# A change to a kernel

A Trainium2 kernel in raw Bass. Each change is traced through the code before it is run; then its result is given, and at the end why.

## The inputs

From the reference program:

~~~python
kernel_name = 'mk_gnn_resnorm_d2_gnn_r8_24da74'
~~~

The reference program's inputs, by name, type and shape:

~~~text
x: float32 [6250, 128]
src: int32 [206250]
dst: int32 [206250]
edge_type_5: int32 [206250]
node_type_3: int32 [6250]
L0_gnn_W1l: float32 [128, 128]
L0_gnn_b1l: float32 [128]
L0_gnn_W1r: float32 [128, 128]
L0_gnn_W2l: float32 [128, 128]
L0_gnn_b2l: float32 [128]
L0_gnn_W2r: float32 [128, 128]
L1_gnn_node_emb: float32 [3, 128]
L1_gnn_W1: float32 [5, 256, 256]
L1_gnn_root1: float32 [256, 256]
L1_gnn_b1: float32 [256]
L1_gnn_W2: float32 [5, 256, 128]
L1_gnn_root2: float32 [256, 128]
L1_gnn_b2: float32 [128]
L1_gnn_W3: float32 [5, 128, 128]
L1_gnn_root3: float32 [128, 128]
L1_gnn_b3: float32 [128]
~~~

## The kernel

This version passes the check below. Parts that the changes do not touch are left out, as marked.

~~~python
from contextlib import ExitStack
import concourse.bass as bass
from concourse import mybir
P = 128
N_NODES = 6250
N_EDGES = 206250
FEAT = 128
WIDE = 256
RELATIONS = 5
NODE_TYPES = 3
EPS = 1e-5
NODE_TILES = -(-N_NODES // P)
# ... lines 13 to 31 left out
PAIR_COLS = 2 * PLANES
REL_COLS = 2 * NODE_TILES * RELATIONS
EXACT = 16
CHUNK_TILES = 3
CHUNK = CHUNK_TILES * P
CHUNKS = -(-NODE_TILES // CHUNK_TILES)
UNIT = 8
BATCH = 4
# ... lines 40 to 45 left out
GROUP_COLS = SPREAD * RELATIONS
WINDOW_TILES = 2
WINDOW = WINDOW_TILES * P
RING = 2 * WINDOW
MESSAGES = 6
ROW = PIECES * FEAT
# ... lines 52 to 57 left out
DENSE_PAIRS = CHUNKS_DENSE * CHUNK // 2
# ... lines 59 to 62 left out
STAGE_PAIRS = STAGE_NODES // 2
# ... lines 64 to 66 left out
COUPLES = DENSE_PAIRS // 2
STAGE_COUPLES = STAGE_PAIRS // 2
EMB_ROWS = (RELATIONS + 1) * NODE_TYPES
SLICE_TILES = (25, 24)
SLICES = len(SLICE_TILES)
SLICE_FIRST = [sum(SLICE_TILES[:n]) for n in range(SLICES)]
SLICE_RING = 3
PIECE_TILES = 7
PIECE_BLOCKS = NODE_TILES // PIECE_TILES
PIECE_RING = PIECE_BLOCKS + 1
# ... lines 77 to 83 left out
        self.tiles = NODE_TILES - CHUNK_TILES * len(self.chunks)
# ... lines 85 to 135 left out
TASKS_BEFORE = [sum(len(p.tasks) for p in PLANS[:v]) for v in range(CONVS + 1)]
# ... lines 137 to 139 left out
def resnorm_gnn(nc, a, out):
# ... lines 141 to 161 left out
    GATHERED = [table_1, table_2.rearrange("n (r f) -> (n r) f", r=RELATIONS), table_3]
    ROWS = [TYPED_ROW, ROW, ROW]
# ... lines 164 to 170 stand in the diff
            size = SIZE[dt]
            for n in shape[1:]:
# ... lines 173 to 182 left out
        (iota16, iota_q, iota_rd, ident, ident16, ones16, ones_row, w_T, bias, eps, j_col, j_real, lane, base_i, bad_i, type_hot, stats, moments, rstd, tile_at, tile_i, row_at, emb_T, last_pair, last_f, within, flags, found, crowd), const_end = lay(
            CONST, ("iota16", [P, P], f16), ("iota_q", [P, REAL_COLS], f16), ("iota_rd", [P, 2 * RELATIONS], f16), ("ident", [P, P], f32),
            ("ident16", [P, P], f16), ("ones16", [P, P], bf16), ("ones_row", [1, P], f32), ("w_T", [P, 4, P], f32), ("bias", [P, 6], f32),
# ... lines 186 to 237 left out
        (w1, w1_root, w2, w2_root, emb_1, emb_root, src_rows, group_code), weights_end = lay(
            X1, ("w1", [P, RELATIONS, WIDE], f32), ("w1_root", [P, WIDE], f32), ("w2", [P, 2, RELATIONS * FEAT], f32), ("w2_root", [P, 2, FEAT], f32),
            ("emb_1", [EMB_AT + EMB_ROWS, RELATIONS * WIDE], f32), ("emb_root", [NODE_TYPES, WIDE], f32),
            ("src_rows", [P, EDGE_TILES], i32), ("group_code", [P, EDGE_TILES, 2], f16))
# ... lines 242 to 248 left out
        (inverse, h_wide), _ = lay(FIN, ("inverse", [P, 2, WINDOW * RELATIONS], f32), ("h_wide", [P, 2, CHUNK], f32))
        (sums, scaled, rest_w, messages, group_hot, root_part), all_end = lay(
            A0, ("sums", [P, RING_COLS], f32), ("scaled", [P, RELATIONS, WINDOW], f32), ("rest_w", [P, RELATIONS * FEAT], f32),
            ("messages", [P, MESSAGES, GROUP, TYPED_ROW], bf16), ("group_hot", [P, MESSAGES, GROUP, GROUP_COLS], bf16), ("root_part", [P, NODES_PADDED], f32))
# ... lines 253 to 255 left out
        (lo_dense_hot, rel_hot, iota_rel, stage), stage_end = lay(
            types_end, ("lo_dense_hot", [P, 2, BATCH, P], bf16), ("rel_hot", [P, 2, BATCH, REL_COLS], bf16), ("iota_rel", [P, REL_COLS], f16),
            ("stage", [P, 2, RELATIONS * NODE_TILES, STAGE_NODES], f8))
        (lo_dense,), lo_dense_end = lay(weights_end, ("lo_dense", [P, DENSE_PAIRS], f32))
        (rel_dense,), rel_dense_end = lay(CODES + NODES_PADDED * 4, ("rel_dense", [P, DENSE_PAIRS], f32))
        (iota_rel_i,), iota_rel_end = lay(types_end + 2048, ("iota_rel_i", [P, REL_COLS], i32))
# ... lines 262 to 293 left out
        FILLS = [("w", 0, 4)] + [(what, b, min(4, EDGE_BLOCKS - b)) for what in ("dst", "typ", "src") for b in range(0, EDGE_BLOCKS, 4)] + [("types", 0, 1)]
        TILE_FILLS = len(FILLS) - 2
        FILL_BANKS = [1, 2, 3]
        COUNT_BANK_P, TYPES_BANK = 0, 7
        bases_at = bank[TYPES_BANK][:, 64:64 + GROUPS]
        CODE_BANKS = [5, 6, 4]
# ... lines 300 to 370 left out
        def prep_scalar(act):
# ... lines 372 to 376 left out
            def keep(n):
                what, b, count = FILLS[n]
# ... lines 379 to 402 left out
            def keep_span(s):
                cols = slice(s * SPAN, min((s + 1) * SPAN, PAIRS))
                width = cols.stop - cols.start
# ... lines 406 to 414 left out
            def keep_rel(s):
                act.wait_ge(rel_turned, s - FIRST_DENSE_SPAN + 1)
                cols, first = SPAN_PAIRS[s], max(0, FIRST_DENSE_PAIR - s * SPAN)
                width = cols.stop - cols.start
# ... lines 419 to 422 left out
        def prep_tensor(pe):
            pe.wait_ge(consts_made, 1)
            pe.wait_ge(w_in, 64)
            def fill(n):
                what, b, count = FILLS[n]
# ... lines 428 to 430 left out
                for m in range(count):
                    if what == "w":
                        mm = pe.transpose(to[:, m * P:(m + 1) * P], w_raw[:, m, :], ident[:, :])
                    elif what == "types":
                        mm = pe.transpose(to[:, 0:NODE_TILES], types_i[:, :].bitcast(f32), ident[0:NODE_TILES, 0:NODE_TILES])
                    else:
                        mm = pe.transpose(to[:, m * P:(m + 1) * P], {"dst": dst_f, "typ": typ_f, "src": src_f}[what][:, b + m, :], ident[:, :])
# ... lines 438 to 441 left out
            for b in range(PAIR_BLOCKS):
                pairs = slice(b * P, min((b + 1) * P, PAIRS))
                for e in range(EDGE_BLOCKS):
                    mm = pe.matmul(bank[COUNT_BANK_P][0:pairs.stop - pairs.start, b:b + 1], passed[:, e, pairs], ones16[:, 0:1],
# ... lines 446 to 454 left out
            def turn_span(s):
# ... lines 456 to 460 left out
                for n, codes in enumerate([lo16, q16, rd16]):
                    for b in range(SPAN_BLOCKS):
                        cols = min(P, PAIRS - (s * SPAN_BLOCKS + b) * P)
                        to = bank[CODE_BANKS[n]][:, b * P // 2:(b * P + cols) // 2].bitcast(f16)
                        mm = pe.transpose(to, codes[0:cols, b, :], ident16[0:cols, 0:cols])
                    mm.then_inc(span_psum, 1)
            def turn_rel(s):
                pe.wait_ge(span_kept, 3 * s + 3)
                for b in range(SPAN_BLOCKS):
                    first = (s * SPAN_BLOCKS + b) * P
                    if first >= FIRST_DENSE_PAIR:
                        cols = min(P, PAIRS - first)
                        mm = pe.transpose(bank[CODE_BANKS[0]][:, b * P // 2:(b * P + cols) // 2].bitcast(f16), rel16[0:cols, b, :], ident16[0:cols, 0:cols])
# ... lines 474 to 603 left out
        high_made, rest_made, middle_made, low_made = sem("high_made"), sem("rest_made"), sem("middle_made"), sem("low_made")
        X1_SPLITS, ROW_SPLITS, H2_SPLITS = CHUNKS, 2 * CHUNKS, 2 * CHUNKS + NODE_TILES
# ... lines 606 to 617 left out
        HALF = [c % 2 for c in range(CHUNKS)]
# ... lines 619 to 624 left out
        BUILD_BANKS, SUM_BANKS, FIN_BANKS = (0, 1, 2, 3), (4, 5), (6, 7)
        COUNT_COLS = slice(BATCH * PAIR_COLS, BATCH * PAIR_COLS + UNIT * 2 * RELATIONS)
# ... lines 627 to 829 left out
        def sage_scalar(act, keep_span, keep_rel):
            def evict(n):
                c, at_batch, i = n // (TICKS * 2), n % (TICKS * 2), n // 2
                act.wait_ge(batch_psum, n + 1)
                if at_batch == 0:
                    if c == 1:
                        act.wait_ge(spilled, 48)
                        act.wait_ge(flags_made, 1)
                    if c >= 2:
                        act.wait_ge(chunk_summed, c - 1)
                        act.wait_ge(crowd_checked, c - 1)
                        act.wait_ge(adjacency_out[HALF[c]], 16 * (c // 2))
                if n % 2 == 1:
                    u = i - units_before(c)
                    g, m = groups_before(c) + u // COUNT_UNITS, u % COUNT_UNITS
                    if m == 0 and g >= 2:
                        act.wait_ge(degrees_made, g - 1)
                        act.wait_ge(counts_out[g % 2], 16 * (g // 2))
                    width = UNIT * 2 * RELATIONS
                    act.copy(count_row[:, g % 2, m * width:(m + 1) * width], bank[BUILD_BANKS[n % 4]][:, COUNT_COLS]).then_inc(counts_kept, 1)
                pairs = bank[BUILD_BANKS[n % 4]][:, 0:BATCH * PAIR_COLS].rearrange("p (m h d) -> p h m d", m=BATCH, d=2)
                to = adjacency[HALF[c]][:, :, at_batch * BATCH * 2:(at_batch + 1) * BATCH * 2].rearrange("p h (m d) -> p h m d", d=2)
                act.copy(to, pairs).then_inc(evicted, 1)
# ... lines 853 to 914 left out
        def sage_vector(vec, span_codes, flags_of_slots, types_of_nodes):
# ... lines 916 to 931 left out
            def degrees(s, n):
                g = groups_before(s) + n
                units = min(COUNT_UNITS, units_of(s) - n * COUNT_UNITS)
                nodes = units * UNIT * 2
# ... lines 936 to 948 left out
            def finish(k, tick):
# ... lines 950 to 981 left out
                else:
# ... lines 983 to 1010 left out
                    if tick == 17:
                        vec.wait_ge(middle_made, X1_SPLITS + seen + 1)
                        vec.wait_ge(rest_made, X1_SPLITS + seen + 1)
                        vec.tensor_tensor(rows[:, :, 2 * P:3 * P], by_tile(rest), rows[:, :, P:2 * P], ALU.subtract).then_inc(low_made, 1)
# ... lines 1015 to 1062 left out
        wide_made, root_psum, root_kept, table_psum = sem("wide_made"), sem("root_psum"), sem("root_kept"), sem("table_psum")
        rows_out = [sem(f"rows_out{n}") for n in range(2)]
        h2_summed, h2_made, h2_turned = sem("h2_summed"), sem("h2_made"), sem("h2_turned")
        h2_out = [sem(f"h2_out{n}") for n in range(2)]
        last_sum, last_turned, out_stored = sem("last_sum"), sem("last_turned"), sem("out_stored")
# ... lines 1068 to 1081 stand in the diff
        assert REL_TICK + REL_BATCHES + 2 < PLANS[0].groups and BATCH == 4
        couple_at = lambda half: half - 2 * (REL_TICK + 1)
# ... lines 1084 to 1088 left out
        ring_window = lambda v, w: slice(w % 2 * WINDOW * RELATIONS, (w % 2 * WINDOW + window_cols(v, w)) * RELATIONS)
        window_cols = lambda v, w: min(WINDOW_TILES, PLANS[v].tiles - w * WINDOW_TILES) * P
        SPILL = slice(RING * RELATIONS, RING_COLS)
        conv_of = lambda i: max(v for v in range(CONVS) if GROUPS_BEFORE[v] <= i)
        marks_of = lambda v, j: TASKS_BEFORE[v] * SLICES + j + 1
        def conv_sync(sp):
            def load_inverse(v, w):
# ... lines 1096 to 1099 left out
                first = w * WINDOW * RELATIONS
                sp.dma_start(inverse[:, f % 2, 0:cols], inverse_d[0:1, first:first + cols].broadcast_to([P, cols])).then_inc(inverse_in[f % 2], 16)
                if v == 0:
                    nodes = min(window_cols(v, w), N_NODES - w * WINDOW)
                    if w >= 2:
                        sp.wait_ge(nodes_spread, w - 1)
                    nodes_in = a["node_type_3"][w * WINDOW:w * WINDOW + nodes].rearrange("(o n) -> o n", o=1)
                    sp.dma_start(types_in[:, w % 2, 0:nodes], nodes_in.broadcast_to([NODE_TYPES, nodes])).then_inc(types_window_in[w % 2], 16)
            def load_slice(v, j):
                J = TASKS_BEFORE[v] * SLICES + j
                (c, r), n = PLANS[v].tasks[j // SLICES], j % SLICES
# ... lines 1111 to 1115 left out
                sp.dma_start(slices[:, J % SLICE_RING, 0:SLICE_TILES[n] * CHUNK].bitcast(bf16), relations_d[c, :, r, cols]).then_inc(slice_in[J % 2], 16)
            def load_block(v, m):
                M = BLOCKS_BEFORE[v] + m
# ... lines 1119 to 1123 left out
                nodes = slice(b * PIECE_TILES * P, (b + 1) * PIECE_TILES * P)
                rows = table_2[nodes, r * ROW:(r + 1) * ROW] if v == 1 else table_3[nodes, :]
                sp.dma_start(pieces[M % PIECE_RING][:, :, :], rows.rearrange("(t p) f -> p t f", p=P)).then_inc(piece_in[M % 3], 16)
            def load_inverse_of(v, k):
                K = TASKS_BEFORE[v] + k
                c, r = PLANS[v].tasks[k]
                if K >= 2:
                    sp.wait_ge(dense_kept, K - 1)
                first = (DENSE_FIRST + c * CHUNK_TILES) * P
                sp.dma_start(inverse_of[:, K % 2, :], inverse_of_d[r:r + 1, first:first + CHUNK].broadcast_to([P, CHUNK])).then_inc(inverse_of_in[K % 2], 16)
# ... lines 1134 to 1151 left out
            for w in range(WINDOWS_1):
                first = w * WINDOW
# ... lines 1154 to 1159 left out
                for t in range(PLANS[0].tiles_of(w)):
                    n = w * WINDOW_TILES + t
                    sp.wait_ge(low_made, ROW_SPLITS + n + 1)
                    sp.dma_start(table_2[first + t * P:first + (t + 1) * P, :], table_rows[:, n % 2, :]).then_inc(rows_out[n % 2], 16)
                if w + 2 < WINDOWS_1:
# ... lines 1165 to 1171 stand in the diff
                    for j in range(2):
                        load_slice(1, j)
# ... lines 1174 to 1220 left out
                            load_x1(i)
            sp.wait_ge(out_stored, 16 * OUTS)
# ... lines 1223 to 1229 stand in the diff
                elif v == 1:
                    pool.wait_ge(rel_rows_in, 16)
# ... lines 1232 to 1245 left out
        def conv_tensor(pe):
            def group(v, g):
# ... lines 1248 to 1253 left out
                for t in range(GROUP):
                    for piece in range(PIECES):
                        mm = pe.matmul(to[:, 0:GROUP_COLS], messages[:, i % MESSAGES, t, piece * P:(piece + 1) * P], group_hot[:, i % MESSAGES, t, :],
                                       start=(t == 0 and piece == 0), stop=(t == GROUP - 1 and piece == PIECES - 1))
                if v == 0:
                    for t in range(GROUP):
                        mm = pe.matmul(to[0:NODE_TYPES, TYPE_COLS:TYPE_COLS + GROUP_COLS], messages[:, i % MESSAGES, t, ROW:ROW + NODE_TYPES], group_hot[:, i % MESSAGES, t, :],
                                       start=(t == 0), stop=(t == GROUP - 1))
                mm.then_inc(group_psum, 1)
            def build(j):
# ... lines 1264 to 1278 stand in the diff
                tile, piece = divmod(at, PIECES)
                K, n = TASKS_BEFORE[v] + k, slice_of(tile)
                J = K * SLICES + n
                within = tile - SLICE_FIRST[n]
                M = BLOCKS_BEFORE[v] + (plan.tasks[k][1] * PIECE_BLOCKS if plan.by_relation else 0) + tile // PIECE_TILES
# ... lines 1284 to 1291 stand in the diff
                    pe.wait_ge(piece_in[M % 3], 16 * (M // 3 + 1))
                slice_of_chunk = slices[:, J % SLICE_RING, 0:SLICE_TILES[n] * CHUNK].rearrange("p (s h) -> p s h", s=CHUNK_STAGES)
                mm = pe.matmul(bank[DENSE_BANKS[K % 2]][:, 0:CHUNK], pieces[M % PIECE_RING][:, tile % PIECE_TILES, piece * P:(piece + 1) * P],
                               slice_of_chunk[:, :, within * STAGE_NODES:(within + 1) * STAGE_NODES], start=(at == 0), stop=(at == TASK_STEPS - 1))
                if within == SLICE_TILES[n] - 1 and piece == PIECES - 1:
                    mm.then_inc(dense_marks, 1)
            def part(k):
                K = TASKS_BEFORE[2] + k
                c, r = PLANS[2].tasks[k]
                pe.wait_ge(dense_kept, K + 1)
                if r == 0 and c < 2:
                    pe.wait_ge(root_kept, WINDOWS_1 + FINS_2)
                elif r == 0:
                    pe.wait_ge(last_sum, PLANS[2].number["chunk", c - 2] + 1)
                pe.matmul(bank[PART_BANKS[c % 2]][:, 0:CHUNK], w3[:, r, :], dense_scaled[:, K % 2, :], start=(r == 0), stop=(r == RELATIONS - 1)).then_inc(part_psum, 1)
            def table(w, t):
# ... lines 1308 to 1317 stand in the diff
                cols = tiles * P
                kind, w = PLANS[v].fins[i]
                nodes = slice(w * WINDOW, w * WINDOW + cols)
                if v == 0:
                    if n == 1:
# ... lines 1323 to 1330 stand in the diff
                                pe.wait_ge(typed_in, 16 * (RELATIONS + 1) * (w + 1))
                                pe.matmul(to[0], emb_all[:, f_cols[0]], typed_all[:, 0:cols], start=False, stop=True)
                            for r in range(RELATIONS):
                                pe.matmul(to[half], w1[:, r, f_cols[half]], scaled[:, r, 0:cols], start=(r == 0), stop=False)
                            pe.matmul(to[half], w1_root[:, f_cols[half]], x1_T[:, nodes], start=False, stop=False)
# ... lines 1336 to 1345 stand in the diff
                elif v == 1:
                    if n == 2:
# ... lines 1348 to 1350 left out
                        pe.wait_ge(rest_made, H2_SPLITS + i)
                        pe.wait_ge(root_kept, WINDOWS_1 + i)
                        for t in range(tiles):
                            pe.transpose(bank[ROOT_BANK][:, t * P:(t + 1) * P], h_wide[:, 1, t * P:(t + 1) * P], ident[:, :])
                        pe.matmul(bank[TABLE_BANKS[0]][:, 0:cols], w3_root[:, :], h_wide[:, 1, 0:cols], start=True, stop=True).then_inc(h2_turned, 1)
                else:
                    if n == 1 and kind == "window":
                        pe.wait_ge(scaled_made, WINDOWS_BEFORE[v] + w + 1)
                        for r in range(RELATIONS):
                            mm = pe.matmul(bank[WIDE_BANK][:, 0:cols], w3[:, r, :], scaled[:, r, 0:cols], start=(r == 0), stop=(r == RELATIONS - 1))
                        mm.then_inc(window_psum, 1)
                    if n == 3:
                        pe.wait_ge(last_sum, i + 1)
                        pe.wait_ge(normed, CHUNKS + i)
                        for t in range(tiles):
                            mm = pe.transpose(bank[ROOT_BANK][:, t * P:(t + 1) * P], h_wide[:, 0, t * P:(t + 1) * P], ident[:, :])
                        mm.then_inc(last_turned, 1)
# ... lines 1368 to 1370 left out
            for v in range(CONVS):
                plan = PLANS[v]
                for half in range(plan.end):
                    if half % 2 == 0 and half < plan.half_ticks:
                        group(v, half // 2)
                    if v == 0:
                        if 0 <= couple_at(half) < COUPLES:
                            build(couple_at(half))
                    if v == 2 and half - 2 in plan.task_end:
                        part(plan.task_end.index(half - 2))
                    if half in plan.step_at:
# ... lines 1382 to 1404 stand in the diff
                    rows = slice(RELATIONS * SLICE_FIRST[n], RELATIONS * (SLICE_FIRST[n] + SLICE_TILES[n]))
                    of_part = stage[:, u % 2, rows, :].rearrange("p (r h) d -> p r (h d)", r=RELATIONS).bitcast(bf16)
                    act.dma_start(relations_d[c, :, :, first // 2:(first + width) // 2], of_part).then_inc(stage_out[u % 2], 16)
            def row_pieces(w, t, step):
                n = w * WINDOW_TILES + t
                rows = table_rows[:, n % 2, :].rearrange("p (r k f) -> p r k f", r=RELATIONS, f=P)
                if step == 0:
                    act.wait_ge(table_psum, n + 1)
# ... lines 1413 to 1419 stand in the diff
                    act.copy(rows[:, :, 1, :], rest_w[:, :].rearrange("p (r f) -> p r f", f=P)).then_inc(middle_made, 1)
            def finish(v, i, n):
# ... lines 1422 to 1424 left out
                nodes = slice(first, first + cols)
                if v == 0:
                    w = i
                    if n == 2:
                        act.wait_ge(window_psum, w + 1)
                        if w:
# ... lines 1431 to 1441 stand in the diff
                    if n == 7 and tiles > 1:
                        row_pieces(w, 1, 0)
                    if n == 9 and tiles > 1:
                        row_pieces(w, 1, 1)
                elif v == 1:
                    rows = h2_rows[:, i % 2, 0:tiles * ROW].rearrange("p (t k f) -> p t k f", t=tiles, f=P)
                    if n == 1:
                        act.wait_ge(h2_summed, i + 1)
                        act.wait_ge(h2_turned, i)
                        act.activation(h_wide[:, 1, 0:cols], h_wide[:, 0, 0:cols], ACT.Relu).then_inc(h2_made, 1)
                    if n == 3:
# ... lines 1453 to 1458 left out
                        act.copy(rows[:, :, 0, :], bank[ROOT_BANK][:, 0:cols].rearrange("p (t f) -> p t f", f=P)).then_inc(high_made, 1)
                        act.activation(root_part[:, nodes], bank[TABLE_BANKS[0]][:, 0:cols], ACT.Identity, bias=bias[:, 5:6]).then_inc(root_kept, 1)
                    if n == 5:
                        act.wait_ge(rest_made, H2_SPLITS + i + 1)
                        act.copy(rows[:, :, 1, :], rest_w[:, 0:cols].rearrange("p (t f) -> p t f", f=P)).then_inc(middle_made, 1)
                    if n == 7:
                        act.wait_ge(low_made, H2_SPLITS + i + 1)
                        act.wait_ge(middle_made, H2_SPLITS + i + 1)
                        act.dma_start(table_3[nodes, :].rearrange("(t p) f -> p t f", p=P), h2_rows[:, i % 2, 0:tiles * ROW].rearrange("p (t f) -> p t f", f=ROW)).then_inc(h2_out[i % 2], 16)
                else:
                    if n == 5:
                        act.wait_ge(variance, CHUNKS + i + 1)
                        act.activation(rstd[:, 0:tiles], moments[:, 0:tiles, 1], ACT.Sqrt, bias=eps[:, 0:1]).then_inc(deviation, 1)
                    if n == 7:
                        act.wait_ge(normed, CHUNKS + i + 1)
                        if i + 1 < FINS_3:
                            act.dma_start(out[nodes, :].rearrange("(t p) f -> p t f", p=P), out_rows[:, 0:tiles, :]).then_inc(out_stored, 16)
# ... lines 1476 to 1479 left out
            for v in range(CONVS):
                plan = PLANS[v]
                for half in range(plan.end):
# ... lines 1483 to 1489 stand in the diff
                        finish(v, *plan.step_at[half])
        def conv_vector(vec):
            step = step_of(vec)
            def onehots(i):
# ... lines 1494 to 1497 left out
                vec.tensor_tensor(group_hot[:, i % MESSAGES, :, :].rearrange("p k (c t) -> p k c t", t=2),
                                  iota16[:, 0:GROUP_COLS].rearrange("p (c t) -> p c t", t=2).unsqueeze(1).broadcast_to(shape),
# ... lines 1500 to 1506 stand in the diff
                op.then_inc(rel_hot_made, 1)
            def add(v, g):
                i = GROUPS_BEFORE[v] + g
                base = vec.value_load(base_i[0:1, g:g + 1], min_val=0, max_val=(RING - 1) * RELATIONS)
# ... lines 1511 to 1513 left out
                from_bank = bank[SUM_BANKS_G[i % 2]]
                if v == 0:
                    vec.tensor_tensor(type_sums[:, ds(base, GROUP_COLS)], type_sums[:, ds(base, GROUP_COLS)], from_bank[0:NODE_TYPES, TYPE_COLS:TYPE_COLS + GROUP_COLS], ALU.add)
                vec.tensor_tensor(sums[:, ds(base, GROUP_COLS)], sums[:, ds(base, GROUP_COLS)], from_bank[:, 0:GROUP_COLS], ALU.add).then_inc(sums_added, 1)
            def dense_out(v, k):
                K = TASKS_BEFORE[v] + k
                c, r = PLANS[v].tasks[k]
                vec.wait_ge(dense_marks, marks_of(v, (k + 1) * SLICES - 1))
                vec.wait_ge(inverse_of_in[K % 2], 16 * (K // 2 + 1))
                if v == 2 and k >= 2:
                    vec.wait_ge(part_psum, k - 1)
                to = relation_acc[:, c, :] if v == 1 and r == 0 else dense_scaled[:, K % 2, :]
                vec.tensor_tensor(to, bank[DENSE_BANKS[K % 2]][:, 0:CHUNK], inverse_of[:, K % 2, :], ALU.mult).then_inc(dense_kept, 1)
                if v == 1 and r:
                    vec.wait_ge(dense_kept, K + 1)
                    step(vec.tensor_tensor(relation_acc[:, c, :], relation_acc[:, c, :], dense_scaled[:, K % 2, :], ALU.add))
# ... lines 1530 to 1560 left out
            def row_pieces(w, t, at_step):
                n = w * WINDOW_TILES + t
                rows = table_rows[:, n % 2, :].rearrange("p (r k f) -> p r k f", r=RELATIONS, f=P)
                if at_step == 0:
                    vec.wait_ge(high_made, ROW_SPLITS + n + 1)
# ... lines 1566 to 1572 stand in the diff
                    vec.tensor_tensor(rows[:, :, 2, :], rest_w[:, :].rearrange("p (r f) -> p r f", f=P), rows[:, :, 1, :], ALU.subtract).then_inc(low_made, 1)
            def finish(v, i, n):
                plan = PLANS[v]
# ... lines 1576 to 1579 left out
                nodes = slice(first, first + cols)
                if v == 0:
                    if n == 0:
                        scale(v, w)
                        vec.wait_ge(types_window_in[w % 2], 16 * (w // 2 + 1))
                        known = min(cols, N_NODES - w * WINDOW)
# ... lines 1586 to 1594 left out
                elif v == 1:
                    rows = h2_rows[:, i % 2, 0:tiles * ROW].rearrange("p (t k f) -> p t k f", t=tiles, f=P)
                    rest_rows = rest_w[:, 0:cols].rearrange("p (t f) -> p t f", f=P)
                    if n == 0:
# ... lines 1599 to 1607 left out
                        vec.tensor_tensor(h_wide[:, 0, 0:cols], summed, root_part[:, nodes], ALU.add).then_inc(h2_summed, 1)
                    if n == 4:
                        vec.wait_ge(high_made, H2_SPLITS + i + 1)
                        vec.wait_ge(low_made, H2_SPLITS + i)
                        vec.tensor_tensor(rest_rows, bank[ROOT_BANK][:, 0:cols].rearrange("p (t f) -> p t f", f=P), rows[:, :, 0, :], ALU.subtract).then_inc(rest_made, 1)
                    if n == 6:
                        vec.wait_ge(middle_made, H2_SPLITS + i + 1)
                        vec.tensor_tensor(rows[:, :, 2, :], rest_rows, rows[:, :, 1, :], ALU.subtract).then_inc(low_made, 1)
                else:
                    if n == 0 and kind == "window":
                        scale(v, w)
                    if n == 2:
                        if kind == "window":
                            vec.wait_ge(window_psum, WINDOWS_1 + w + 1)
                            from_bank = bank[WIDE_BANK]
                        else:
                            vec.wait_ge(part_psum, (w + 1) * RELATIONS)
                            from_bank = bank[PART_BANKS[w % 2]]
# ... lines 1626 to 1630 left out
                        step(vec.tensor_tensor(h_wide[:, 0, 0:cols], from_bank[:, 0:cols], root_part[:, nodes], ALU.add))
                        vec.scalar_tensor_tensor(out=h_wide[:, 0, 0:cols], in0=h_wide[:, 0, 0:cols], scalar=0.0, in1=x1_window[:, i % 2, 0:cols], op0=ALU.max, op1=ALU.add).then_inc(last_sum, 1)
                    if n == 4:
                        vec.wait_ge(last_turned, i + 1)
                        for t in range(tiles):
                            op = vec.bn_stats(stats[:, t, :], bank[ROOT_BANK][:, t * P:(t + 1) * P])
# ... lines 1637 to 1640 left out
                    if n == 6:
# ... lines 1642 to 1646 left out
                        for t in range(tiles):
                            op = vec.tensor_scalar(out_rows[:, t, :], bank[ROOT_BANK][:, t * P:(t + 1) * P], moments[:, t, 0:1], rstd[:, t:t + 1], ALU.subtract, ALU.mult)
                        op.then_inc(normed, 1)
            vec.wait_ge(x1_kept, CHUNKS)
# ... lines 1651 to 1657 stand in the diff
                onehots(i)
            for v in range(CONVS):
                plan = PLANS[v]
# ... lines 1661 to 1668 stand in the diff
                            onehots(i + LEAD)
                        add(v, half // 2)
# ... lines 1671 to 1678 left out
        general_d = lambda name, width=FEAT: dram(name, (NODES_PADDED, width))
# ... lines 1680 to 1708 left out
        before = lambda counts, n: sum(counts[:n])
        GATHERING = [0] + [1] * (len(GENERAL) - 1)
        def general_scalar(act):
# ... lines 1712 to 1718 left out
            def embedded(t, nodes, done):
                act.dma_start(g_type[0:1, 0:nodes], a["node_type_3"][ds(t * P, nodes)].rearrange("(o n) -> o n", o=1)).then_inc(gs_tables, 16)
# ... lines 1721 to 1765 left out
                    act.dma_start(g_in_rows[:, :], p["rows"][ds(t * P, P), :]).then_inc(gs_tile_in, 16)
# ... lines 1767 to 1805 left out
        def general_tensor(pe):
# ... lines 1807 to 1809 left out
            for n, p in enumerate(GENERAL):
# ... lines 1811 to 1820 left out
                with pe.Fori(0, NODE_TILES) as t:
# ... lines 1822 to 1826 left out
                    for o in range(outs):
# ... lines 1828 to 1830 left out
                        mm = pe.matmul(bank[2][:, cols], root[:, cols], g_in_T[:, :], start=False, stop=True)
                    mm.then_inc(gs_psum, 1)
                    if p["last"]:
                        pe.wait_ge(gs_sum, tiles + 1)
                        for o in range(outs):
                            mm = pe.transpose(bank[3][:, o * P:(o + 1) * P], g_sum[:, o, :], ident[:, :])
                        mm.then_inc(gs_back, 1)
        def general_vector(vec):
# ... lines 1839 to 1847 left out
            for n, p in enumerate(GENERAL):
                R = p["relations"]
                base = steps_before(n) + 1
# ... lines 1851 to 1974 left out
~~~

## The check

Each version is built for the chip and then run in the instruction-level simulator with its race detector on. The run must end, and the outputs must be finite and agree with the reference within bounds. A version can fail by a data race, a semaphore race, a deadlock, NaN or inf, wrong values, a read of memory that it has not written, or a refusal by the build. The simulator fills memory that was never written with NaN and refuses most reads of bytes that still belong to an earlier tile.

## Change 1, to the kernel above

~~~diff
--- before.py
+++ after.py
@@ -164,7 +164,10 @@
     ctx = ExitStack()
     with ctx:
         sem = lambda name: ctx.enter_context(nc.semaphore(name))
-        bank = [ctx.enter_context(nc.psum_tensor(f"bank{n}", [P, 512], f32)) for n in range(8)]
+        low_banks = [ctx.enter_context(nc.psum_tensor(f"bank{n}", [P, 512], f32)) for n in range(2)]
+        couple_banks = [ctx.enter_context(nc.psum_tensor(f"couple_bank{n}", [P, 2, 512], f32)) for n in range(2)]
+        high_banks = [ctx.enter_context(nc.psum_tensor(f"bank{n}", [P, 512], f32)) for n in range(6, 8)]
+        bank = low_banks + [pair[:, n, :] for pair in couple_banks for n in range(2)] + high_banks
         SIZE = {f32: 4, i32: 4, bf16: 2, f16: 2, f8: 1}
         FIRST, END = 16512, 229344
         def at(offset, name, shape, dt=f32):
@@ -1068,14 +1071,16 @@
         dense_codes_in, iota_rel_made = sem("dense_codes_in"), sem("iota_rel_made")
         emb_in, typed_in = sem("emb_in"), sem("typed_in")
         rel_hot_made, rel_psum, stage_out = sem("rel_hot_made"), sem("rel_psum"), [sem(f"stage_out{n}") for n in range(2)]
-        rel_evicted = [sem(f"rel_evicted{n}") for n in range(SLICES)]
+        rel_evicted = sem("rel_evicted")
         rel_rows_in, w3_in = sem("rel_rows_in"), sem("w3_in")
         slice_in, piece_in = [sem(f"slice_in{n}") for n in range(2)], [sem(f"piece_in{n}") for n in range(3)]
         dense_marks, dense_kept, part_psum = sem("dense_marks"), sem("dense_kept"), sem("part_psum")
         inverse_of_in, x1_in = [sem(f"inverse_of_in{n}") for n in range(2)], [sem(f"x1_in{n}") for n in range(2)]
         LEAD = 4
         SUM_BANKS_G, DENSE_BANKS, WIDE_BANK, ROOT_BANK, TABLE_BANKS = (0, 1), (2, 3), 4, 5, (6, 7)
-        REL_BANKS, PART_BANKS = DENSE_BANKS, TABLE_BANKS
+        PART_BANKS = TABLE_BANKS
+        WIDE_1, ROOT_1 = bank[6][:, 0:2 * WINDOW], bank[6][:, 0:WINDOW]
+        TABLES_1 = (bank[7][:, 0:3 * P], bank[6][:, WINDOW:WINDOW + 2 * P])
         TYPE_COLS = 128
         FIRST_CUT = 3 * P
         REL_TICK = 2
@@ -1165,7 +1170,7 @@
                     load_inverse(0, w + 2)
                 if w == WINDOWS_1 - 3:
                     sp.wait_ge(rel_hot_made, REL_BATCHES)
-                    sp.wait_ge(rel_psum, COUPLES * SLICES)
+                    sp.wait_ge(rel_psum, COUPLES)
                     sp.dma_start(rel_rows[:, :], row_rel_d[:, 0:GROUP * PLANS[1].groups]).then_inc(rel_rows_in, 16)
                     for n in range(2):
                         sp.wait_ge(stage_out[n], 16 * SLICES * (STAGES // 2))
@@ -1223,7 +1228,10 @@
         def conv_pool(pool):
             for n in range(2):
                 pool.wait_ge(typed_out[n], 16 * len(range(n, CHUNKS, 2)))
-            pool.iota(iota_rel_i[:, :], [[P // 2, RELATIONS], [1, NODE_TILES], [512, 2]], base=0, channel_multiplier=0).then_inc(iota_rel_made, 1)
+            for n in range(SLICES):
+                first, width = 2 * RELATIONS * SLICE_FIRST[n], 2 * RELATIONS * SLICE_TILES[n]
+                pool.iota(iota_rel_i[:, first:first + width], [[P // 2, RELATIONS], [1, SLICE_TILES[n]], [512, 2]],
+                          base=SLICE_FIRST[n], channel_multiplier=0).then_inc(iota_rel_made, 1)
             for v in range(CONVS):
                 if v == 0:
                     pool.wait_ge(rgcn_in, 80)
@@ -1264,15 +1272,11 @@
                 b, m = divmod(2 * j, BATCH)
                 if m == 0:
                     pe.wait_ge(rel_hot_made, b + 1)
-                for n in range(SLICES):
-                    if j:
-                        pe.wait_ge(rel_evicted[n], j)
-                    of_part = slice(2 * SLICE_FIRST[n], 2 * (SLICE_FIRST[n] + SLICE_TILES[n]))
-                    width = 2 * SLICE_TILES[n] * RELATIONS
-                    for q in range(2):
-                        hot = rel_hot[:, b % 2, m + q, :].rearrange("p (r c) -> p r c", r=RELATIONS)[:, :, of_part]
-                        mm = pe.matmul(bank[REL_BANKS[n]][:, q * width:(q + 1) * width], lo_dense_hot[:, b % 2, m + q, :], hot, start=True, stop=True)
-                    mm.then_inc(rel_psum, 1)
+                if j >= 2:
+                    pe.wait_ge(rel_evicted, j - 1)
+                for q in range(2):
+                    mm = pe.matmul(couple_banks[j % 2][:, q, 0:REL_COLS], lo_dense_hot[:, b % 2, m + q, :], rel_hot[:, b % 2, m + q, :], start=True, stop=True)
+                mm.then_inc(rel_psum, 1)
             def dense(v, step):
                 plan = PLANS[v]
                 k, at = divmod(step, TASK_STEPS)
@@ -1284,8 +1288,8 @@
                 if at == 0:
                     if K >= 2:
                         pe.wait_ge(dense_kept, K - 1)
-                    else:
-                        pe.wait_ge(rel_evicted[K], COUPLES)
+                    elif K == 0:
+                        pe.wait_ge(rel_evicted, COUPLES)
                 if within == 0 and piece == 0:
                     pe.wait_ge(slice_in[J % 2], 16 * (J // 2 + 1))
                 if tile % PIECE_TILES == 0 and piece == 0:
@@ -1308,10 +1312,11 @@
                 n = w * WINDOW_TILES + t
                 pe.wait_ge(wide_made, w + 1)
                 pe.wait_ge(rest_made, ROW_SPLITS + n)
+                pe.wait_ge(root_kept, w + 1)
                 nodes = slice(t * P, (t + 1) * P)
                 for b, cols in enumerate((slice(0, FIRST_CUT), slice(FIRST_CUT, RELATIONS * FEAT))):
                     for half in range(2):
-                        mm = pe.matmul(bank[TABLE_BANKS[b]][:, 0:cols.stop - cols.start], h_wide[:, half, nodes], w2[:, half, cols], start=(half == 0), stop=(half == 1))
+                        mm = pe.matmul(TABLES_1[b], h_wide[:, half, nodes], w2[:, half, cols], start=(half == 0), stop=(half == 1))
                 mm.then_inc(table_psum, 1)
             def finish(v, i, n):
                 tiles = PLANS[v].tiles_of(i)
@@ -1323,8 +1328,9 @@
                         pe.wait_ge(scaled_made, w + 1)
                         if w == 0:
                             pe.wait_ge(emb_in, 16 * (RELATIONS + 1))
-                        pe.wait_ge(wide_made, w)
-                        to = [bank[WIDE_BANK][:, half * WINDOW:half * WINDOW + cols] for half in range(2)]
+                        pe.wait_ge(root_kept, w)
+                        pe.wait_ge(rest_made, ROW_SPLITS + w * WINDOW_TILES)
+                        to = [WIDE_1[:, half * WINDOW:half * WINDOW + cols] for half in range(2)]
                         f_cols = [slice(half * P, (half + 1) * P) for half in range(2)]
                         for half in range(2):
                             if half:
@@ -1336,10 +1342,10 @@
                         pe.matmul(to[1], emb_all[:, f_cols[1]], typed_all[:, 0:cols], start=False, stop=True).then_inc(window_psum, 1)
                     if n == 3:
                         pe.wait_ge(wide_made, w + 1)
-                        pe.wait_ge(root_kept, w)
                         for half in range(2):
-                            mm = pe.matmul(bank[ROOT_BANK][:, 0:cols], w2_root[:, half, :], h_wide[:, half, 0:cols], start=(half == 0), stop=(half == 1))
+                            mm = pe.matmul(ROOT_1[:, 0:cols], w2_root[:, half, :], h_wide[:, half, 0:cols], start=(half == 0), stop=(half == 1))
                         mm.then_inc(root_psum, 1)
+                    if n == 4:
                         table(w, 0)
                     if n == 6 and tiles > 1:
                         table(w, 1)
@@ -1382,23 +1388,18 @@
                         finish(v, *plan.step_at[half])
                     for step in plan.steps_at(half):
                         dense(v, step)
-        def evict(engine, n, j):
+        def evict(act, j):
             u, m = divmod(j, STAGE_COUPLES)
-            engine.wait_ge(rel_psum, j * SLICES + n + 1)
+            act.wait_ge(rel_psum, j + 1)
             if m == 0 and u >= 2:
-                engine.wait_ge(stage_out[u % 2], 16 * SLICES * (u // 2))
-            rows = slice(RELATIONS * SLICE_FIRST[n], RELATIONS * (SLICE_FIRST[n] + SLICE_TILES[n]))
-            from_bank = bank[REL_BANKS[n]][:, 0:4 * SLICE_TILES[n] * RELATIONS].rearrange("p (q c d) -> p c q d", q=2, d=2)
-            to = stage[:, u % 2, rows, 4 * m:4 * m + 4].rearrange("p c (q d) -> p c q d", q=2)
-            if n == 0:
-                engine.copy(to, from_bank, saturate=False).then_inc(rel_evicted[n], 1)
-            else:
-                engine.tensor_copy(to, from_bank, saturate=False).then_inc(rel_evicted[n], 1)
+                act.wait_ge(stage_out[u % 2], 16 * SLICES * (u // 2))
+            from_banks = couple_banks[j % 2][:, :, 0:REL_COLS].rearrange("p q (c d) -> p c q d", d=2)
+            to = stage[:, u % 2, :, 4 * m:4 * m + 4].rearrange("p c (q d) -> p c q d", q=2)
+            act.copy(to, from_banks, saturate=False).then_inc(rel_evicted, 1)
         def conv_scalar(act):
             def store_stage(u):
                 c, s = divmod(u, CHUNK_STAGES)
-                for n in range(SLICES):
-                    act.wait_ge(rel_evicted[n], (u + 1) * STAGE_COUPLES)
+                act.wait_ge(rel_evicted, (u + 1) * STAGE_COUPLES)
                 for n in range(SLICES):
                     width = SLICE_TILES[n] * STAGE_NODES
                     first = SLICE_FIRST[n] * CHUNK + s * width
@@ -1413,7 +1414,7 @@
                     if n >= 2:
                         act.wait_ge(rows_out[n % 2], 16 * (n // 2))
                     for b, at_r, count in ((0, 0, 3), (1, 3, 2)):
-                        op = act.copy(rows[:, at_r:at_r + count, 0, :], bank[TABLE_BANKS[b]][:, 0:count * P].rearrange("p (r f) -> p r f", f=P))
+                        op = act.copy(rows[:, at_r:at_r + count, 0, :], TABLES_1[b].rearrange("p (r f) -> p r f", f=P))
                     op.then_inc(high_made, 1)
                 else:
                     act.wait_ge(rest_made, ROW_SPLITS + n + 1)
@@ -1431,11 +1432,11 @@
                             act.wait_ge(root_psum, w)
                             act.wait_ge(table_psum, w * WINDOW_TILES)
                         for half in range(2):
-                            op = act.activation(h_wide[:, half, 0:cols], bank[WIDE_BANK][:, half * WINDOW:half * WINDOW + cols], ACT.Relu, bias=bias[:, 2 + half:3 + half])
+                            op = act.activation(h_wide[:, half, 0:cols], WIDE_1[:, half * WINDOW:half * WINDOW + cols], ACT.Relu, bias=bias[:, 2 + half:3 + half])
                         op.then_inc(wide_made, 1)
                     if n == 4:
                         act.wait_ge(root_psum, w + 1)
-                        act.activation(root_part[:, nodes], bank[ROOT_BANK][:, 0:cols], ACT.Identity, bias=bias[:, 4:5]).then_inc(root_kept, 1)
+                        act.activation(root_part[:, nodes], ROOT_1[:, 0:cols], ACT.Identity, bias=bias[:, 4:5]).then_inc(root_kept, 1)
                         row_pieces(w, 0, 0)
                     if n == 6:
                         row_pieces(w, 0, 1)
@@ -1483,7 +1484,7 @@
                     if v == 0:
                         j = couple_at(half)
                         if 0 <= j < COUPLES:
-                            evict(act, 0, j)
+                            evict(act, j)
                         if j - 3 >= 0 and (j - 3) % STAGE_COUPLES == STAGE_COUPLES - 1 and j - 3 < COUPLES:
                             store_stage((j - 3) // STAGE_COUPLES)
                     if half in plan.step_at:
@@ -1500,7 +1501,7 @@
                                   group_code[:, g * GROUP:(g + 1) * GROUP, :].unsqueeze(2).broadcast_to(shape), ALU.is_equal).then_inc(group_hot_made, 1)
             def dense_onehots(b):
                 if b >= 2:
-                    vec.wait_ge(rel_psum, (b - 1) * SLICES * BATCH // 2)
+                    vec.wait_ge(rel_psum, (b - 1) * BATCH // 2)
                 for m in range(BATCH):
                     vec.tensor_scalar(lo_dense_hot[:, b % 2, m, :], iota16[:, :], lo_dense[:, b * BATCH + m:b * BATCH + m + 1], None, ALU.is_equal)
                     op = vec.tensor_scalar(rel_hot[:, b % 2, m, :], iota_rel[:, :], rel_dense[:, b * BATCH + m:b * BATCH + m + 1], None, ALU.is_equal)
@@ -1566,7 +1567,7 @@
                     vec.wait_ge(low_made, ROW_SPLITS + n)
                     for b, at_r, count in ((0, 0, 3), (1, 3, 2)):
                         op = vec.tensor_tensor(rest_w[:, at_r * P:(at_r + count) * P].rearrange("p (r f) -> p r f", f=P),
-                                               bank[TABLE_BANKS[b]][:, 0:count * P].rearrange("p (r f) -> p r f", f=P), rows[:, at_r:at_r + count, 0, :], ALU.subtract)
+                                               TABLES_1[b].rearrange("p (r f) -> p r f", f=P), rows[:, at_r:at_r + count, 0, :], ALU.subtract)
                     op.then_inc(rest_made, 1)
                 else:
                     vec.wait_ge(middle_made, ROW_SPLITS + n + 1)
@@ -1651,7 +1652,7 @@
             vec.memset(type_sums[:, :], 0.0)
             vec.memset(node_hot[:, :], 0.0)
             step(vec.memset(sums[:, :], 0.0))
-            vec.wait_ge(iota_rel_made, 1)
+            vec.wait_ge(iota_rel_made, SLICES)
             step(vec.tensor_copy(iota_rel[:, :], iota_rel_i[:, :]))
             vec.wait_ge(rgcn_in, 80)
             for i in range(LEAD):
@@ -1661,8 +1662,6 @@
                 if v == 1:
                     vec.wait_ge(table_psum, NODE_TILES)
                 for half in range(plan.end):
-                    if v == 0 and 0 <= couple_at(half - 1) < COUPLES:
-                        evict(vec, 1, couple_at(half - 1))
                     if half % 2 == 0 and half < plan.half_ticks:
                         i = GROUPS_BEFORE[v] + half // 2
                         if i + LEAD < GROUPS_BEFORE[CONVS]:
~~~

### Trace

1. The hunks, in order.
 - PSUM: `bank` becomes two single-bank tensors, two `[P, 2, 512]` pairs as banks 2 to 5, and two single banks 6 and 7.
 - Names: `rel_evicted` becomes one semaphore and `REL_BANKS` goes. `WIDE_1`, `ROOT_1` and `TABLES_1` place conv 0's window results in banks 6 and 7.
 - SP: `rel_psum` target becomes `COUPLES`.
 - Pool: two iotas replace one.
 - PE: `build` writes whole couples. `dense` waits on the single semaphore. `table`, wide and root get new banks and waits, and `table(w, 0)` moves from n=3 to n=4.
 - ACT: `evict` takes whole couples; wide, root and row reads move to the new banks.
 - DVE: it loses its eviction, and the `rel_psum`, `iota_rel_made` and table-bank operands change.

2. PSUM space. Each pair is 2 × 512 × 4 = 4 KiB, two banks. 2 + 4 + 2 = 8 banks, exactly the memory. `pair[:, n, :]` is a `[P, 512]` view, and every printed use slices `bank[n]` again, as the old code already sliced views (`rel_hot[...].rearrange(...)[:, :, of_part]`). Bitcasts such as `bank[CODE_BANKS[n]][:, ...].bitcast(f16)` already acted on a sliced view. This closes.

3. Does the new one-hot order match what the stage expects? Slice 0 has first = 0, width = 2·5·25 = 250, pattern 5 × 25 × 2 = 250. Slice 1 has first = 250, width = 240, pattern 5 × 24 × 2 = 240. The total is 490 = `REL_COLS`. The value at (r, h, d) is 64r + SLICE_FIRST + h + 512d, the same code set as before, permuted. With d innermost, couple column c is r·25 + h in slice 0 and 125 + r·24 + h in slice 1. `store_stage` takes rows 0:125 and 125:245 as `(r h)` with r = 5. The old eviction produced this same row order, since the matmul picked `[r, of_part]`. Values agree.

4. Is the iota handshake complete? Two Pool increments, and DVE waits `iota_rel_made, SLICES` = 2, both the only increments printed. No partial count can satisfy it, and each iota writes disjoint columns. Closed by that wait.

5. Matmul operands in `build`: output `couple_banks[j % 2][:, q, 0:REL_COLS]` is 490 fp32 = 1960 bytes, inside one bank. The Trainium skill's PSUM page limits one matmul output to one 2 KiB bank. q=0 and q=1 go to different banks, so the second start flag clears nothing of the first. Legal.

6. Couple ring. j=0 and j=1 run without a wait, on pairs 0 and 1. j=2 waits `rel_evicted >= 1`, so couple 0 has been read. j=3 waits for 2. A middle j=10 waits for 9, meaning couples 0 to 8 are read, and reuses couple 8's pair. ACT evicts j only at `rel_psum >= j + 1`. PE writing j and ACT reading j-1 use different banks. The last couple follows the same rule. No collision.

7. First use of banks 4 and 5 by couples (they were `SUM_BANKS` of the previous phase). `build(0)` waits `rel_hot_made >= 1`; DVE makes that after `vec.wait_ge(x1_kept, CHUNKS)`. x1 is made from those sums, so their reads precede it; the reading lines themselves are left out. Banks 2 and 3 had this role already.

8. `evict` operands. Source `[p, c=245, q=2, d=2]` with steps 2, 512, 1; destination is `4*m:4*m + 4` split into q, d. Both shapes are p, 245, 2, 2. One ACT read spans two banks, which the skill's advanced-details page allows for trn2. 980 elements is small. Every element read was written by q=0 or q=1. ACT reads PSUM and writes f8 to SBUF, as before.

9. Stage slots. At u=2, m=0, ACT waits `stage_out[0] >= 16*2*1 = 32`, both slice stores of stage 0. `store_stage(u)` waits `(u + 1) * STAGE_COUPLES`, increments which this same ACT queue has already issued (j-3), so it cannot stall for ever. DVE no longer writes the stage, and its own `stage_out` wait went with that write.

10. Counts after `rel_psum` falls to one per couple. `dense_onehots(b)` at b=2 waits 1·4//2 = 2 = couples 0 and 1, which are batch 0, whose slot is reused. b=3 waits 4. SP waits `COUPLES`, the final total, before `rel_rows` lands. Consistent. `dense` K=0 waits `rel_evicted, COUPLES`; K=1 comes later on PE's queue, so bank 3 is covered too.

11. Bank 6 now carries three things; trace it at w=0. n=1: PE waits `scaled_made 1`, `root_kept 0`, `rest_made >= ROW_SPLITS`, and writes all 512 columns. Old readers of bank 6 in the sage phase are behind `x1_kept` on DVE, then `scaled_made`, plus all earlier splits. n=2: ACT reads after `window_psum 1`, then `wide_made 1`. n=3: PE waits `wide_made 1`, writes columns 0:256. n=4: ACT reads after `root_psum 1`, `root_kept 1`.

12. Can `table(0, 0)` hit ACT's root read in bank 6? It waits `root_kept >= w + 1 = 1`, then writes bank 7 columns 0:384 and bank 6 columns 256:512. Widths 384 and 256 equal the two `w2` slices. ACT copies after `table_psum 1`; DVE subtracts after `high_made`; `table(0, 1)` waits `rest_made ROW_SPLITS + 1`, after both reads. Only one engine holds the bank at each moment.

13. Window boundary, w=12: PE waits `root_kept 12` and `rest_made ROW_SPLITS + 24`: all 24 tiles of windows 0 to 11 subtracted, and hence their ACT copies done too. The dropped `wide_made, w` is implied by `root_kept, w`, a later ACT operation. The dropped root wait at n=3 has moved to n=1. The last window, w=24, has one tile: wide uses 0:128 and 256:384, and rest needs 48. Fits.

14. Accumulation flags with a shared bank: half 0's closing `emb_all` matmul is issued before half 1's first `start=(r == 0)`, so the bank-wide clear on the second start finds half 0 complete. Root and tables each start after the previous result was read. Sums hold.

15. Deadlock? PE at n=4 waits for ACT's root copy, which in the same half follows only `evict(act, j)`; that needs `build(j)`, issued by PE before `finish`. ACT then waits for `table_psum` after it has already raised `root_kept`. At n=1, PE needs DVE's n=8-type split of the previous window. The DVE step numbers and `step_at` are left out; `step_at` holds one step per half, and ACT's wide wait on `table_psum, w * WINDOW_TILES` already assumed the previous window's tables came first. No cycle appears in printed lines.

16. Later phases. Conv 1 writes bank 5 after `root_kept, WINDOWS_1 + i`, raised by ACT after all its evictions, and bank 6 after `rest_made, H2_SPLITS + i`, which covers every table tile. `PART_BANKS` keep their waits. Conv 2's bank 4 comes after these on PE.

17. Weighing: no fault was found. The riskiest new access is `table(w, 0)` writing bank 6 beside the root result, closed by `pe.wait_ge(root_kept, w + 1)`; the next is the n=1 overwrite, closed by the `rest_made` wait, whose only residual risk is the unseen step schedule. The forecast is a pass.

Verdict before the run: it passes the check (chance of passing: 84 in 100).

### Result

The version passed the check. It also gave the right result on a Trainium2 chip.

## Why change 1 passed

A near version failed with a data race:

~~~text
PsumBankConflict: PSUM bank conflict (core 0): Activation READ(couple_bank) and the earlier DVE READ(couple_bank) both use PSUM bank 2, partitions 0-31, and nothing orders them: the earlier instruction is DVE instruction #1871 and engine Activation is only synchronized with DVE instructions through #1867.
Prior Instruction I-79212 : DVE TensorCopy wait:S[rel_psum]>=2 out=[dt.float8e4@stage_156_set+4000:[[15680, 128], [32, 120], [1, 4]]] in=[dt.float32@couple_bank_set+250:[[1024, 128], [2, 120], [512, 2], [1, 2]]]  update:S[rel_evicted1]++1
[cut]
~~~

From that version to this one (the hunks that bear on the fault; 11 others are left out):

~~~diff
--- before.py
+++ after.py
@@ -166,6 +166,7 @@
         sem = lambda name: ctx.enter_context(nc.semaphore(name))
         low_banks = [ctx.enter_context(nc.psum_tensor(f"bank{n}", [P, 512], f32)) for n in range(2)]
-        couple_bank = ctx.enter_context(nc.psum_tensor("couple_bank", [P, 2, 512], f32))
-        bank = low_banks + [couple_bank[:, n, :] for n in range(2)] + [ctx.enter_context(nc.psum_tensor(f"bank{n}", [P, 512], f32)) for n in range(4, 8)]
+        couple_banks = [ctx.enter_context(nc.psum_tensor(f"couple_bank{n}", [P, 2, 512], f32)) for n in range(2)]
+        high_banks = [ctx.enter_context(nc.psum_tensor(f"bank{n}", [P, 512], f32)) for n in range(6, 8)]
+        bank = low_banks + [pair[:, n, :] for pair in couple_banks for n in range(2)] + high_banks
         SIZE = {f32: 4, i32: 4, bf16: 2, f16: 2, f8: 1}
         FIRST, END = 16512, 229344
@@ -1071,5 +1072,5 @@
         emb_in, typed_in = sem("emb_in"), sem("typed_in")
         rel_hot_made, rel_psum, stage_out = sem("rel_hot_made"), sem("rel_psum"), [sem(f"stage_out{n}") for n in range(2)]
-        rel_evicted = [sem(f"rel_evicted{n}") for n in range(SLICES)]
+        rel_evicted = sem("rel_evicted")
         rel_rows_in, w3_in = sem("rel_rows_in"), sem("w3_in")
         slice_in, piece_in = [sem(f"slice_in{n}") for n in range(2)], [sem(f"piece_in{n}") for n in range(3)]
@@ -1271,9 +1273,9 @@
                 if m == 0:
                     pe.wait_ge(rel_hot_made, b + 1)
-                if j:
-                    for n in range(SLICES):
-                        pe.wait_ge(rel_evicted[n], j)
+                if j >= 2:
+                    pe.wait_ge(rel_evicted, j - 1)
                 for q in range(2):
-                    pe.matmul(couple_bank[:, q, 0:REL_COLS], lo_dense_hot[:, b % 2, m + q, :], rel_hot[:, b % 2, m + q, :], start=True, stop=True).then_inc(rel_psum, 1)
+                    mm = pe.matmul(couple_banks[j % 2][:, q, 0:REL_COLS], lo_dense_hot[:, b % 2, m + q, :], rel_hot[:, b % 2, m + q, :], start=True, stop=True)
+                mm.then_inc(rel_psum, 1)
             def dense(v, step):
                 plan = PLANS[v]
@@ -1385,21 +1389,16 @@
                     for step in plan.steps_at(half):
                         dense(v, step)
-        def evict(engine, n, j):
+        def evict(act, j):
             u, m = divmod(j, STAGE_COUPLES)
-            engine.wait_ge(rel_psum, 2 * j + 2)
+            act.wait_ge(rel_psum, j + 1)
             if m == 0 and u >= 2:
-                engine.wait_ge(stage_out[u % 2], 16 * SLICES * (u // 2))
-            rows = slice(RELATIONS * SLICE_FIRST[n], RELATIONS * (SLICE_FIRST[n] + SLICE_TILES[n]))
-            from_bank = couple_bank[:, :, REL_FIRST[n]:REL_FIRST[n] + REL_WIDTH[n]].rearrange("p q (c d) -> p c q d", d=2)
-            to = stage[:, u % 2, rows, 4 * m:4 * m + 4].rearrange("p c (q d) -> p c q d", q=2)
-            if n == 0:
-                engine.copy(to, from_bank, saturate=False).then_inc(rel_evicted[n], 1)
-            else:
-                engine.tensor_copy(to, from_bank, saturate=False).then_inc(rel_evicted[n], 1)
+                act.wait_ge(stage_out[u % 2], 16 * SLICES * (u // 2))
+            from_banks = couple_banks[j % 2][:, :, 0:REL_COLS].rearrange("p q (c d) -> p c q d", d=2)
+            to = stage[:, u % 2, :, 4 * m:4 * m + 4].rearrange("p c (q d) -> p c q d", q=2)
+            act.copy(to, from_banks, saturate=False).then_inc(rel_evicted, 1)
         def conv_scalar(act):
             def store_stage(u):
                 c, s = divmod(u, CHUNK_STAGES)
-                for n in range(SLICES):
-                    act.wait_ge(rel_evicted[n], (u + 1) * STAGE_COUPLES)
+                act.wait_ge(rel_evicted, (u + 1) * STAGE_COUPLES)
                 for n in range(SLICES):
                     width = SLICE_TILES[n] * STAGE_NODES
@@ -1486,5 +1485,5 @@
                         j = couple_at(half)
                         if 0 <= j < COUPLES:
-                            evict(act, 0, j)
+                            evict(act, j)
                         if j - 3 >= 0 and (j - 3) % STAGE_COUPLES == STAGE_COUPLES - 1 and j - 3 < COUPLES:
                             store_stage((j - 3) // STAGE_COUPLES)
@@ -1664,6 +1663,4 @@
                     vec.wait_ge(table_psum, NODE_TILES)
                 for half in range(plan.end):
-                    if v == 0 and 0 <= couple_at(half - 1) < COUPLES:
-                        evict(vec, 1, couple_at(half - 1))
                     if half % 2 == 0 and half < plan.half_ticks:
                         i = GROUPS_BEFORE[v] + half // 2
~~~

The easiest place to break is the read of a bank pair holding both slices. Each couple's `REL_COLS` columns put slices 0 and 1 in the same two banks, so two engines evicting one slice each would read one bank together. One engine now reads: `act.copy(to, from_banks, saturate=False).then_inc(rel_evicted, 1)`, and the `evict(vec, 1, ...)` call is gone.

The near version kept both readers. ACT and DVE waited on the same `rel_psum` count, with nothing between them. Its message names `Activation READ(couple_bank)` and the earlier `DVE READ(couple_bank)` on PSUM bank 2; the DVE TensorCopy starts at `couple_bank_set+250`, slice 1's first column. The PSUM page gives the rule: two engines on one bank and quadrant at once collide, read against read included. The kernel before the change was safe because each slice had its own bank, `bank[REL_BANKS[n]]`.

PE against ACT is ordered by `pe.wait_ge(rel_evicted, j - 1)` and the alternating `couple_banks[j % 2]`. Moving conv 0's results into banks 6 and 7 frees banks 4 and 5; `root_kept` and `rest_made` order them.

The trace in hindsight. The forecast was right. Step 6 settles PE against ACT, step 8 names ACT as the reader, and steps 1 and 9 note that DVE's eviction and stage write are gone; but no step asks about two readers of one pair, the risk the near version shows.

Step 6, "j=0 and j=1 run without a wait": j=0 has m = 0 and waits `rel_hot_made` at 1; only the `rel_evicted` wait is skipped. Step 15, "follows only `evict(act, j)`": `store_stage` can stand before `finish` in that half too; its wait needs j - 2 evictions, already queued, so the conclusion stands.

Steps 7, 11, 15 and 16 lean on left-out lines: the reuse of sage banks, `step_at`, and whether all evictions precede the last `root_kept`. The pass settles those for the checker, and the chip run gave the right result.

To carry over. When matmul results are packed so that two evicting engines' parts share a PSUM bank, check that one engine reads the bank or that a wait orders the readers; disjoint columns and two reads do not help.
